# A change to a kernel

A Trainium2 kernel in Tile. Each change is traced through the code before it is run; then its result is given, and at the end why.

## The inputs

The reference program's inputs, by name, type and shape:

~~~text
x: float32 [16, 256, 256]
itok_B_0_6: int32 [16]
L0_cond_down_w: float32 [8, 256, 128]
L0_cond_down_b: float32 [8, 128]
L0_cond_up_w: float32 [8, 128, 256]
L0_cond_up_b: float32 [8, 256]
L0_cond_ln_g: float32 [8, 256]
L0_cond_ln_b: float32 [8, 256]
L0_ffn_gate_w: float32 [256, 8]
L0_ffn_gate_b: float32 [8]
L0_ffn_sh_w1: float32 [256, 1024]
L0_ffn_sh_b1: float32 [1024]
L0_ffn_sh_w2: float32 [1024, 256]
L0_ffn_sh_b2: float32 [256]
L0_ffn_ew1: float32 [8, 256, 1024]
L0_ffn_eb1: float32 [8, 1024]
L0_ffn_ew2: float32 [8, 1024, 256]
L0_ffn_eb2: float32 [8, 256]
~~~

## The kernel

This version passes the check below.

~~~python
from contextlib import ExitStack
import concourse.bass as bass
import concourse.tile as tile
from concourse import mybir
from concourse.bass import ds
from concourse.masks import make_identity
from concourse._compat import with_exitstack
F32 = mybir.dt.float32
F16 = mybir.dt.float16
BF16 = mybir.dt.bfloat16
I32 = mybir.dt.int32
AF = mybir.ActivationFunctionType
ALU = mybir.AluOpType
AX = mybir.AxisListType
PSUM = bass.MemoryType.PSUM
DRAM = bass.MemoryType.DRAM
P = 128
NB = 16
S = 256
D = 256
FF = 1024
E = 8
NT = NB * S
NTILE = NT // P
NC = FF // P
KC = D // P
BLK = 256
NBLK = (2 * NT + E * (BLK - 1)) // BLK
NDYN = NBLK - E
NV = E * NT + NDYN * BLK
NBUF = 3
GRP = 4
TG = 1024
PUMP = [0, 0, 0, 0] + [6] * 14
N_TAB = 1
MID = (0, 1, 2, 3, 4, 5)
O_W1 = 0
O_W2 = 2 * KC * FF
WCOLS = O_W2 + 2 * NC * D
TAILF = 12 + D
EXP_MASK = 0x7F800000
S_BITS = float((127 + 14 + 127) << 23)
R_BITS = float(14 << 23)
LN_EPS = 1e-5
RSQRT_SEED = float(0x5F3759DF)
@with_exitstack
def adapter_moe_kernel(
    ctx: ExitStack,
    tc: tile.TileContext,
    x: bass.AP,
    xT: bass.AP,
    ids: bass.AP,
    adp: bass.AP,
    rows: bass.AP,
    lngb: bass.AP,
    gate_w: bass.AP,
    gate_b: bass.AP,
    ew: bass.AP,
    eb2: bass.AP,
    sb2: bass.AP,
    out: bass.AP,
):
    nc = tc.nc
    keep = ctx.enter_context(tc.tile_pool(name="keep", bufs=1))
    hp = ctx.enter_context(tc.tile_pool(name="hp", bufs=2))
    dp = ctx.enter_context(tc.tile_pool(name="dp", bufs=1, space=DRAM))
    ps_a = ctx.enter_context(tc.tile_pool(name="ps_a", bufs=3, space=PSUM))
    ps_y = ctx.enter_context(tc.tile_pool(name="ps_y", bufs=2, space=PSUM))
    ps_t = ctx.enter_context(tc.tile_pool(name="ps_t", bufs=3, space=PSUM))
    scr = dp.tile([E, P, WCOLS], F16, tag="scr", name="scr")
    scrt = dp.tile([E, P, TAILF], F32, tag="scrt", name="scrt")
    xrow = dp.tile([NT, 2 * D], F16, tag="xrow", name="xrow")
    idx = dp.tile([NV, 1], I32, tag="idx", name="idx")
    yrow = dp.tile([2 * NT + NV, D], F32, tag="yrow", name="yrow")
    def const(shape, dt, name):
        return keep.tile(shape, dt, tag=name, name=name)
    base = const([P, NTILE, D], F32, "base")
    xlnT = const([P, NB, 2, KC, S], F16, "xlnT")
    wsh = const([P, WCOLS], F16, "wsh")
    tsh = const([P, 12], F32, "tsh")
    L = const([P, NTILE, E], F32, "L")
    oh = const([P, 2, NTILE, E], F32, "oh")
    m1 = const([P, NTILE], F32, "m1")
    sli = const([P, 2, NTILE], I32, "sli")
    tst = [const([P, TAILF], F32, f"tst{i}") for i in range(NBUF)]
    ident = const([P, P], F16, "ident")
    make_identity(nc, ident)
    def pow2_scales(m, s_bits, r_bits):
        n = m.shape[1]
        e = hp.tile([P, n], I32, tag=f"p2e{n}", name=f"p2e{n}")
        nc.vector.tensor_scalar(m, m, 1e-18, None, ALU.max)
        nc.vector.tensor_scalar(e, m.bitcast(I32), EXP_MASK, None, ALU.bitwise_and)
        nc.vector.tensor_scalar(s_bits.bitcast(I32), e, -1.0, S_BITS, ALU.mult, ALU.add)
        nc.vector.tensor_scalar(r_bits.bitcast(I32), e, R_BITS, None, ALU.subtract)
    def allmax(dst, src):
        nc.gpsimd.partition_all_reduce(dst, src, P, bass.bass_isa.ReduceOp.max)
    ids_sb = const([1, NB], I32, "ids_sb")
    nc.sync.dma_start(ids_sb, ids)
    gw32 = const([P, KC, E], F32, "gw32")
    nc.sync.dma_start(gw32, gate_w)
    gb_t = const([P, 32], F32, "gb_t")
    nc.sync.dma_start(gb_t, lngb)
    sb2_b = const([P, D], F32, "sb2_b")
    nc.sync.dma_start(sb2_b, sb2.partition_broadcast(P))
    gateb_b = const([P, E], F32, "gateb_b")
    nc.sync.dma_start(gateb_b, gate_b.partition_broadcast(P))
    amx0 = const([P, 3], F32, "amx0")
    nc.vector.tensor_reduce(amx0[:, 0:1], gb_t[:, 0:16], AX.X, ALU.max, apply_absolute_value=True)
    nc.vector.tensor_reduce(amx0[:, 1:2], gb_t[:, 16:32], AX.X, ALU.max, apply_absolute_value=True)
    nc.vector.tensor_reduce(amx0[:, 2:3], gw32, AX.XY, ALU.max, apply_absolute_value=True)
    amx = const([P, 3], F32, "amx")
    allmax(amx, amx0)
    hbound = const([P, 1], F32, "hbound")
    nc.vector.tensor_tensor(hbound, amx[:, 0:1], amx[:, 1:2], ALU.add)
    nc.vector.tensor_scalar(hbound, hbound, 256.0, None, ALU.mult)
    mx = const([P, 2], F32, "mx")
    nc.vector.tensor_scalar(mx[:, 0:1], amx[:, 0:1], 16.0, amx[:, 1:2], ALU.mult, ALU.add)
    nc.vector.tensor_copy(mx[:, 1:2], amx[:, 2:3])
    sx = const([P, 2], F32, "sx")
    rx = const([P, 2], F32, "rx")
    pow2_scales(mx, sx, rx)
    rlog = const([P, 1], F32, "rlog")
    nc.vector.tensor_tensor(rlog, rx[:, 0:1], rx[:, 1:2], ALU.mult)
    gw = const([P, 2, KC, E], F16, "gw")
    nc.vector.tensor_scalar(gw[:, 0], gw32, sx[:, 1:2], None, ALU.mult)
    nc.vector.scalar_tensor_tensor(
        gw[:, 1], gw32, sx[:, 1:2], gw[:, 0], ALU.mult, ALU.subtract
    )
    def rsqrt(pool, r, v):
        V = nc.vector
        t = pool.tile([P, 2], F32, tag="rs_t", name="rs_t")
        a = pool.tile([P, 2], F32, tag="rs_a", name="rs_a")
        ri = r.bitcast(I32)
        V.tensor_scalar(ri, v.bitcast(I32), 1, None, ALU.logical_shift_right)
        V.tensor_scalar(ri, ri, -1.0, RSQRT_SEED, ALU.mult, ALU.add)
        V.tensor_scalar(a, v, -0.5, None, ALU.mult)
        for _ in range(3):
            V.tensor_tensor(t, r, r, ALU.mult)
            V.tensor_tensor(t, t, a, ALU.mult)
            V.scalar_tensor_tensor(r, t, 1.5, r, ALU.add, ALU.mult)
    half = const([P, 2], F32, "half")
    nc.gpsimd.memset(half, 0.5)
    def mlp_steps(xin, w, tail, evac):
        hh = hp.tile([P, 2, NC, BLK], F16, tag="hh", name="hh")
        w1 = w[:, O_W1 : O_W1 + 2 * KC * FF].rearrange("p (l k f) -> p l k f", l=2, k=KC)
        w2 = w[:, O_W2 : O_W2 + 2 * NC * D].rearrange("p (l c d) -> p l c d", l=2, c=NC)
        st = {}
        def g1(c):
            if c % 4 == 0:
                st["h"] = hp.tile([P, 4, BLK], F32, tag="h32", name="h32")
            h32 = st["h"]
            pa = ps_a.tile([P, BLK], F32, tag="pa", name="pa")
            seq = [(wl, xl, k) for k in range(KC) for wl, xl in ((0, 0), (0, 1), (1, 0))]
            for i, (wl, xl, k) in enumerate(seq):
                nc.tensor.matmul(
                    pa,
                    w1[:, wl, k, c * P : (c + 1) * P],
                    xin[:, xl, k, :],
                    start=i == 0,
                    stop=i == len(seq) - 1,
                )
            nc.scalar.activation(
                h32[:, c % 4, :],
                pa,
                AF.Gelu_apprx_tanh,
                bias=tail[:, c : c + 1],
                scale=tail[:, 8:9],
            )
            if c % 4 == 3:
                hi = hh[:, 0, c - 3 : c + 1, :]
                nc.vector.tensor_scalar(hi, h32, tail[:, 9:10], None, ALU.mult)
                nc.vector.scalar_tensor_tensor(
                    hh[:, 1, c - 3 : c + 1, :], h32, tail[:, 9:10], hi, ALU.mult, ALU.subtract
                )
        def g2(c):
            if c == 0:
                st["py"] = ps_y.tile([P, 2, D], F32, tag="py", name="py")
            py = st["py"]
            t = c // 4
            seq = [
                (hl, wl, k)
                for k in range((c % 4) * 2, (c % 4) * 2 + 2)
                for hl, wl in ((0, 0), (0, 1), (1, 0))
            ]
            for i, (hl, wl, k) in enumerate(seq):
                mm = nc.tensor.matmul(
                    py[:, t, :],
                    hh[:, hl, k, t * P : (t + 1) * P],
                    w2[:, wl, k, :],
                    start=c % 4 == 0 and i == 0,
                    stop=c % 4 == 3 and i == len(seq) - 1,
                )
                last_mm[:] = [getattr(mm, "ins", mm)]
            if c == 7:
                evac(py)
        return g1, g2
    pend = []
    last_mm = []
    def unit_steps(unit):
        g1, g2 = unit
        prev = pend.pop() if pend else None
        pend.append(g2)
        for c in range(NC):
            g1(c)
            yield
            if prev is not None:
                prev(c)
                yield
    def run_unit(unit):
        for _ in unit_steps(unit):
            pass
    def flush():
        g2 = pend.pop()
        for c in range(NC):
            g2(c)
    def shared_unit(b):
        def evac(py):
            dst = base[:, 2 * b : 2 * b + 2, :]
            nc.vector.scalar_tensor_tensor(dst, py, tsh[:, 10:11], dst, ALU.mult, ALU.add)
        return mlp_steps(xlnT[:, b], wsh, tsh, evac)
    wst = []
    def alloc_wst(pool):
        i = len(wst)
        wst.append(pool.tile([P, WCOLS], F16, tag=f"wst{i}", name=f"wst{i}", bufs=1))
    def prep_load(e):
        wf = []
        for h, n in ((0, 2056), (1, 2048)):
            t = wp.tile([P, 2056], F32, tag="wf", name="wf", bufs=2)
            nc.sync.dma_start(t[:, 0:n], ew[e, :, h * 2056 : h * 2056 + n])
            wf.append(t)
        return wf
    def prep_scales(e, wf):
        m0 = wp.tile([P, 3], F32, tag="m0", name="m0")
        m = wp.tile([P, 3], F32, tag="m", name="m")
        sc = wp.tile([P, 3], F32, tag="sc", name="sc")
        tl = wp.tile([P, 12], F32, tag="tl", name="tl")
        rc = wp.tile([P, 3], F32, tag="rc", name="rc")
        for h in range(2):
            jk = wp.tile([P, 2048], BF16, tag="jk", name="jk", bufs=1)
            nc.scalar.activation(jk, wf[h][:, 0:2048], AF.Square, accum_out=m0[:, h : h + 1])
        nc.gpsimd.tensor_tensor(m0[:, 0:2], m0[:, 0:2], half, ALU.pow)
        nc.vector.tensor_reduce(
            m0[:, 2:3], wf[0][:, 2048:2056], AX.X, ALU.max, apply_absolute_value=True
        )
        allmax(m, m0)
        nc.vector.tensor_scalar(m[:, 2:3], m[:, 0:1], hbound, m[:, 2:3], ALU.mult, ALU.add)
        pow2_scales(m, sc, rc)
        nc.vector.tensor_copy(tl[:, 0:8], wf[0][:, 2048:2056])
        nc.vector.tensor_tensor(tl[:, 8:9], rx[:, 0:1], rc[:, 0:1], ALU.mult)
        nc.vector.tensor_copy(tl[:, 9:10], sc[:, 2:3])
        nc.vector.tensor_tensor(
            tl[:, 10:12],
            rc[:, 1:2].broadcast_to([P, 2]),
            rc[:, 2:3].broadcast_to([P, 2]),
            ALU.mult,
        )
        return wf, sc, tl
    def prep_split(e, st):
        wf, sc, tl = st
        w = wsh if e == E else wst[e % NBUF]
        tail = tsh if e == E else tst[e % NBUF]
        nc.vector.tensor_copy(tail[:, 0:12], tl)
        if e < E:
            nc.sync.dma_start(tail[:, 12 : 12 + D], eb2[e : e + 1, :].partition_broadcast(P))
        for h, o in ((0, O_W1), (1, O_W2)):
            hi, lo = w[:, o : o + 2048], w[:, o + 2048 : o + 4096]
            src, sp = wf[h][:, 0:2048], sc[:, h : h + 1]
            nc.scalar.activation(hi, src, AF.Copy, scale=sp)
            nc.vector.scalar_tensor_tensor(lo, src, sp, hi, ALU.mult, ALU.subtract)
    def store_split(e):
        for o in (O_W1, O_W2):
            nc.sync.dma_start(scr[e, :, o : o + 4096], wst[e % NBUF][:, o : o + 4096])
        nc.sync.dma_start(scrt[e], tst[e % NBUF])
    def prep_expert(e, wf):
        prep_split(e, prep_scales(e, wf))
    def adapter_load(ap, b):
        xt = ap.tile([P, 2, D], F32, tag="xt", name="xt", bufs=4)
        nc.sync.dma_start(xt, x[b * S : (b + 1) * S, :].rearrange("(t p) d -> p t d", p=P))
        xTt = ap.tile([P, KC, S], F32, tag="xTt", name="xTt")
        nc.sync.dma_start(xTt, xT[b])
        pid = nc.sync.value_load(ids_sb[0:1, b : b + 1], min_val=0, max_val=7)
        wa = ap.tile([P, 513], F32, tag="wa", name="wa")
        nc.sync.dma_start(wa, adp[ds(pid, 1)].rearrange("o p f -> (o p) f"))
        rw = ap.tile([P, 3, D], F32, tag="rw", name="rw", bufs=4)
        nc.sync.dma_start(
            rw.rearrange("p r d -> p (r d)"), rows[ds(pid, 1), :].partition_broadcast(P)
        )
        return xt, xTt, wa, rw
    def adapter_x(ap, loaded):
        xt, xTt, wa, rw = loaded
        y = ap.tile([P, 2, D], F32, tag="y", name="y", bufs=3)
        nc.gpsimd.tensor_tensor(y, xt, rw[:, 0:1, :].broadcast_to([P, 2, D]), ALU.add)
        return xt, xTt, wa, rw, y
    def adapter_y(ap, b, loaded):
        xt, xTt, wa, rw, y = loaded
        pz = ps_t.tile([P, S], F32, tag="pt", name="pz")
        for k in range(KC):
            nc.tensor.matmul(
                pz, wa[:, k * P : (k + 1) * P], xTt[:, k, :], start=k == 0, stop=k == KC - 1
            )
        zT = ap.tile([P, S], F32, tag="zT", name="zT")
        nc.scalar.activation(zT, pz, AF.Relu, bias=wa[:, 512:513])
        py = ps_t.tile([P, 2, D], F32, tag="pt", name="pya")
        for t in range(2):
            nc.tensor.matmul(
                py[:, t, :], zT[:, t * P : (t + 1) * P], wa[:, 256:512], start=True, stop=True
            )
        nc.vector.tensor_tensor(y, py, y, ALU.add)
        st = ap.tile([P, 2, 6], F32, tag="st", name="st")
        mv = ap.tile([P, 2, 2], F32, tag="mv", name="mv")
        for t in range(2):
            nc.vector.bn_stats(st[:, t, :], y[:, t, :])
            nc.vector.bn_aggr(mv[:, t, :], st[:, t, :])
        ve = ap.tile([P, 2], F32, tag="ve", name="ve")
        nc.vector.tensor_scalar(ve, mv[:, :, 1], LN_EPS, None, ALU.add)
        rstd = ap.tile([P, 2], F32, tag="rstd", name="rstd")
        rsqrt(ap, rstd, ve)
        return xt, rw, y, mv, rstd
    def adapter_ln(ap, b, st):
        xt, rw, y, mv, rstd = st
        xn = ap.tile([P, 2, D], F32, tag="xn", name="xn")
        for t in range(2):
            nc.vector.scalar_tensor_tensor(
                y[:, t, :], y[:, t, :], mv[:, t, 0:1], rw[:, 1, :], ALU.subtract, ALU.mult
            )
        for t in range(2):
            nc.vector.scalar_tensor_tensor(
                xn[:, t, :], y[:, t, :], rstd[:, t : t + 1], rw[:, 2, :], ALU.mult, ALU.add
            )
        hl = ap.tile([P, 2, 2, D], F16, tag="hl", name="hl")
        nc.scalar.activation(hl[:, :, 0, :], xn, AF.Copy, scale=sx[:, 0:1])
        nc.vector.scalar_tensor_tensor(
            hl[:, :, 1, :], xn, sx[:, 0:1], hl[:, :, 0, :], ALU.mult, ALU.subtract
        )
        nc.gpsimd.tensor_tensor(base[:, 2 * b : 2 * b + 2, :], xn, xt, ALU.add)
        nc.sync.dma_start(
            xrow[b * S : (b + 1) * S, :].rearrange("(t p) f -> p t f", p=P),
            hl.rearrange("p t l d -> p t (l d)"),
        )
        pt = ps_t.tile([P, 2, KC, S], F16, tag="pt", name="ptx")
        for t in range(2):
            for l in range(2):
                for k in range(KC):
                    nc.tensor.transpose(
                        pt[:, l, k, t * P : (t + 1) * P],
                        hl[:, t, l, k * P : (k + 1) * P],
                        ident,
                    )
        nc.scalar.activation(xlnT[:, b], pt, AF.Copy)
    def gate(b):
        pg = ps_t.tile([P, 2, E], F32, tag="pt", name="pg")
        for t in range(2):
            tok = slice(t * P, (t + 1) * P)
            seq = [(xl, wl, k) for k in range(KC) for xl, wl in ((0, 0), (0, 1), (1, 0))]
            for i, (xl, wl, k) in enumerate(seq):
                nc.tensor.matmul(
                    pg[:, t, :], xlnT[:, b, xl, k, tok], gw[:, wl, k, :],
                    start=i == 0, stop=i == len(seq) - 1,
                )
        nc.vector.scalar_tensor_tensor(
            L[:, 2 * b : 2 * b + 2, :], pg, rlog,
            gateb_b.unsqueeze(1).broadcast_to([P, 2, E]), ALU.mult, ALU.add,
        )
    def iota_f(n, name, base=0, step=1, cm=0, dt=F32):
        ti = const([P, n], I32, name + "_i")
        nc.gpsimd.iota(ti, pattern=[[step, n]], base=base, channel_multiplier=cm)
        if dt is I32:
            return ti
        tf = const([P, n], dt, name)
        nc.vector.tensor_copy(tf, ti)
        return tf
    rev8 = iota_f(E, "rev8", base=E, step=-1)
    vbase = iota_f(E, "vbase", step=NT)
    iota128 = iota_f(P, "iota128", dt=F16)
    iota_p = iota_f(1, "iota_p", cm=1)
    tokid = iota_f(2 * NTILE, "tokid", step=P, cm=1, dt=I32)
    ltri = const([P, P], F16, "ltri")
    nc.vector.tensor_scalar(ltri, iota128, iota_p, None, ALU.is_gt)
    ones = const([P, P], F16, "ones")
    nc.vector.memset(ones, 1.0)
    mc = const([P, NTILE // GRP + 1, E], F16, "mc")
    nc.vector.memset(mc[:, 0, :], 0.0)
    def route(rp, g):
        V = nc.vector
        j0 = g * GRP
        TJ = [P, GRP, E]
        js = slice(j0, j0 + GRP)
        rev_b = rev8.unsqueeze(1).broadcast_to(TJ)
        def rt(shape, dt, name):
            return rp.tile(shape, dt, tag=name, name=name)
        def first_max(src, m, o):
            i = rt([P, GRP], F32, "imax")
            t = rt(TJ, F32, "fm")
            V.tensor_reduce(m, src, AX.X, ALU.max)
            V.tensor_tensor(t, src, m.unsqueeze(2).broadcast_to(TJ), ALU.is_ge)
            V.tensor_tensor(t, t, rev_b, ALU.mult)
            V.tensor_reduce(i, t, AX.X, ALU.max)
            V.tensor_tensor(o, rev_b, i.unsqueeze(2).broadcast_to(TJ), ALU.is_equal)
        Lg = L[:, js, :]
        first_max(Lg, m1[:, js], oh[:, 0, js, :])
        L2 = rt(TJ, F32, "L2")
        V.scalar_tensor_tensor(L2, oh[:, 0, js, :], -3.0e38, Lg, ALU.mult, ALU.add)
        m2 = rt([P, GRP], F32, "m2")
        first_max(L2, m2, oh[:, 1, js, :])
        M = rt(TJ, F16, "M")
        V.tensor_tensor(M, oh[:, 0, js, :], oh[:, 1, js, :], ALU.add)
        pr = ps_t.tile(TJ, F32, tag="pt", name="pr")
        nc.tensor.matmul(pr, ltri, M, start=True, stop=False)
        for j in range(GRP - 1):
            n = GRP - 1 - j
            nc.tensor.matmul(
                pr[:, j + 1 :, :], ones, M[:, j : j + 1, :].broadcast_to([P, n, E]),
                start=False, stop=False,
            )
        nc.tensor.matmul(
            pr, ones, mc[:, g : g + 1, :].broadcast_to(TJ), start=False, stop=True
        )
        ms = rt([P, E], F32, "ms")
        V.tensor_reduce(ms, M.rearrange("p j e -> p e j"), AX.X, ALU.add)
        V.tensor_tensor(mc[:, g + 1, :], mc[:, g, :], ms, ALU.add)
        slot = rt(TJ, F32, "slot")
        V.tensor_tensor(slot, pr, vbase.unsqueeze(1).broadcast_to(TJ), ALU.add)
        t2 = rt([P, 2, GRP, E], F32, "t2")
        V.tensor_tensor(
            t2, oh[:, :, js, :], slot.unsqueeze(1).broadcast_to([P, 2, GRP, E]), ALU.mult
        )
        sl = rt([P, 2, GRP], F32, "sl")
        V.tensor_reduce(sl, t2, AX.X, ALU.add)
        V.tensor_copy(sli[:, :, js], sl)
        todo.extend((c, j) for j in range(j0, j0 + GRP) for c in range(2))
    todo = []
    def scatter_ids(n):
        for _ in range(min(n, len(todo))):
            c, j = todo.pop(0)
            ins = nc.gpsimd.indirect_dma_start(
                out=idx[:, :],
                out_offset=bass.IndirectOffsetOnAxis(ap=sli[:, c, j : j + 1], axis=0),
                in_=tokid[:, c * NTILE + j : c * NTILE + j + 1],
                in_offset=None,
            )
            apart("isc", ins)
    def apart(group, ins):
        ins = getattr(ins, "ins", ins)
        tc.declare_no_dep(ins, group=group, reason="rows of the scatters differ")
        tc.add_to_no_dep_group(group, ins)
    meta = const([P, 2, NDYN], I32, "meta")
    itab = const([P, 2, NBLK], I32, "itab")
    gtab = const([P, 2, NBLK], I32, "gtab")
    NTH = NT // BLK
    thr = iota_f(NTH, "thr", step=BLK)
    io8 = iota_f(E, "io8")
    ios = iota_f(NDYN, "ios")
    q1 = const([P, 1], F32, "q1")
    nc.vector.tensor_scalar(q1, iota_p, float(E), None, ALU.subtract)
    isdyn = const([P, 1], F32, "isdyn")
    nc.vector.tensor_scalar(isdyn, iota_p, float(E), None, ALU.is_ge)
    stat_row = const([P, 1], F32, "stat_row")
    nc.vector.tensor_scalar(stat_row, iota_p, float(E), float(NTH), ALU.is_lt, ALU.mult)
    nc.vector.tensor_tensor(stat_row, stat_row, iota_p, ALU.mult)
    vrow = const([P, E], F32, "vrow")
    nc.vector.tensor_scalar(vrow, vbase, 1.0 / BLK, 1.0, ALU.mult, ALU.add)
    ident32 = const([P, P], F32, "ident32")
    nc.vector.tensor_copy(ident32, ident)
    def block_table(rp):
        V = nc.vector
        def rt(shape, dt, name):
            return rp.tile(shape, dt, tag=name, name=name)
        pc = ps_t.tile([P, E], F32, tag="pt", name="pc")
        nc.tensor.matmul(pc, ones, mc[:, NTILE // GRP, :], start=True, stop=True)
        cnt = rt([P, E], F32, "cnt")
        V.tensor_copy(cnt, pc)
        c1 = rt([P, E, NTH], F32, "c1")
        V.tensor_tensor(
            c1,
            cnt.unsqueeze(2).broadcast_to([P, E, NTH]),
            thr.unsqueeze(1).broadcast_to([P, E, NTH]),
            ALU.is_gt,
        )
        nb = rt([P, E], F32, "nb")
        V.tensor_reduce(nb, c1[:, :, 1:], AX.X, ALU.add)
        ea = rt([P, E], F32, "ea")
        eb = rt([P, E], F32, "eb")
        V.tensor_copy(ea, nb)
        ends, dst = ea, eb
        for sh in (1, 2, 4):
            V.tensor_copy(dst[:, 0:sh], ends[:, 0:sh])
            V.tensor_tensor(dst[:, sh:], ends[:, sh:], ends[:, : E - sh], ALU.add)
            ends, dst = dst, ends
        off = rt([P, E], F32, "off")
        V.tensor_tensor(off, nb, ends, ALU.subtract)
        V.tensor_tensor(off, off, vrow, ALU.add)
        ce = rt([P, E], F32, "ce")
        ebp = rt([P, 1], F32, "ebp")
        row = rt([P, 1], F32, "row")
        inv = rt([P, 1], F32, "inv")
        rowi = rt([P, 1], I32, "rowi")
        V.tensor_scalar(ce, ends, q1, None, ALU.is_le)
        V.tensor_reduce(ebp, ce, AX.X, ALU.add)
        V.scalar_tensor_tensor(ce, io8, ebp, off, ALU.is_equal, ALU.mult)
        V.tensor_reduce(row, ce, AX.X, ALU.add)
        V.tensor_scalar(inv, ebp, float(E), float(E * NTH), ALU.is_equal, ALU.mult)
        V.tensor_tensor(row, row, inv, ALU.add)
        V.tensor_scalar(row, row, q1, isdyn, ALU.add, ALU.mult)
        V.tensor_scalar(row, row, stat_row, float(NV // BLK - 1), ALU.add, ALU.min)
        V.tensor_copy(rowi, row)
        itT = rt([P, BLK], I32, "itT")
        nc.gpsimd.indirect_dma_start(
            out=itT[:, :],
            out_offset=None,
            in_=idx.rearrange("(r c) o -> r (c o)", c=BLK),
            in_offset=bass.IndirectOffsetOnAxis(ap=rowi[:, 0:1], axis=0),
        )
        itf = rt([P, BLK], F32, "itf")
        V.tensor_copy(itf, itT)
        pi = ps_t.tile([P, 2, P], F32, tag="pt", name="pi")
        for t in range(2):
            nc.tensor.transpose(pi[:, t, :], itf[:, t * P : (t + 1) * P], ident32)
        V.tensor_copy(itab, pi[:, :, 0:NBLK])
        V.tensor_scalar(gtab, itab, NT - 1, None, ALU.bitwise_and)
        TD = [P, NDYN, E]
        c2 = rt(TD, F32, "c2")
        V.tensor_tensor(
            c2,
            ends.unsqueeze(1).broadcast_to(TD),
            ios.unsqueeze(2).broadcast_to(TD),
            ALU.is_le,
        )
        ext = rt([P, NBUF + NDYN], F32, "ext")
        V.tensor_copy(ext[:, 0:NBUF], io8[:, E - NBUF : E])
        V.tensor_reduce(ext[:, NBUF:], c2, AX.X, ALU.add)
        V.tensor_scalar(ext[:, NBUF:], ext[:, NBUF:], float(E - 1), None, ALU.min)
        chg = rt([P, NDYN], F32, "chg")
        V.tensor_tensor(chg, ext[:, NBUF:], ext[:, 0:NDYN], ALU.not_equal)
        V.tensor_copy(meta[:, 0, :], ext[:, NBUF:])
        V.tensor_copy(meta[:, 1, :], chg)
    w1t = const([P, NTILE], F32, "w1t")
    w2t = const([P, NTILE], F32, "w2t")
    def top2_weights(rp):
        V = nc.vector
        T8 = [P, NTILE, E]
        def rt(shape, name):
            return rp.tile(shape, F32, tag=name, name=name, bufs=1)
        tmp = rt(T8, "tmp")
        ex = rt(T8, "ex")
        V.tensor_tensor(tmp, L, m1.unsqueeze(2).broadcast_to(T8), ALU.subtract)
        nc.scalar.activation(ex, tmp, AF.Exp)
        rs = rt([P, NTILE], "rs")
        V.tensor_reduce(rs, ex, AX.X, ALU.add)
        V.reciprocal(rs, rs)
        pv = rt([P, 2, NTILE], "pv")
        for c in range(2):
            V.tensor_tensor(tmp, ex, oh[:, c], ALU.mult)
            V.tensor_reduce(pv[:, c, :], tmp, AX.X, ALU.add)
            V.tensor_tensor(pv[:, c, :], pv[:, c, :], rs, ALU.mult)
        den = rt([P, NTILE], "den")
        V.tensor_tensor(den, pv[:, 0, :], pv[:, 1, :], ALU.add)
        V.tensor_scalar(den, den, 1e-9, None, ALU.add)
        V.reciprocal(den, den)
        V.tensor_tensor(w1t, pv[:, 0, :], den, ALU.mult)
        V.tensor_tensor(w2t, pv[:, 1, :], den, ALU.mult)
    alloc_wst(keep)
    wp = ctx.enter_context(tc.tile_pool(name="wp", bufs=2))
    with tc.tile_pool(name="ap", bufs=2) as ap, tc.tile_pool(name="rp", bufs=1) as rp:
        fill = rp.tile([P, NV // P], I32, tag="fill", name="fill")
        nc.gpsimd.iota(fill, pattern=[[1, NV // P]], base=2 * NT, channel_multiplier=NV // P)
        nc.sync.dma_start(idx.rearrange("(p c) o -> p (c o)", p=P), fill)
        def shared_steps():
            for b in range(NB):
                for _ in unit_steps(shared_unit(b)):
                    yield False
                yield True
        fillers = shared_steps()
        def pump(n):
            for _ in range(n):
                next(fillers)
        def whole_unit():
            while not next(fillers, True):
                pass
        ld = {i: adapter_load(ap, i) for i in range(2)}
        ys = {}
        ld[0] = adapter_x(ap, ld[0])
        if True:
            for i in range(NB + 2):
                if i + 2 < NB:
                    ld[i + 2] = adapter_load(ap, i + 2)
                if i == 0:
                    wf = prep_load(E)
                if i + 1 < NB:
                    ld[i + 1] = adapter_x(ap, ld[i + 1])
                if i < NB:
                    ys[i] = adapter_y(ap, i, ld.pop(i))
                if i == 1:
                    prep_expert(E, wf)
                if i == 8:
                    prep_expert(0, prep_load(0))
                pump(PUMP[i] // 3)
                if 0 <= i - 1 < NB:
                    adapter_ln(ap, i - 1, ys.pop(i - 1))
                pump(PUMP[i] // 3)
                if 0 <= i - 2 < NB:
                    gate(i - 2)
                    if (2 * (i - 2) + 2) % GRP == 0:
                        route(rp, (2 * (i - 2) + 2) // GRP - 1)
                scatter_ids(5 if i < NB + 1 else 99)
                pump(PUMP[i] - 2 * (PUMP[i] // 3))
        block_table(rp)
        for _ in range(N_TAB):
            whole_unit()
    cp = ctx.enter_context(tc.tile_pool(name="cp", bufs=3))
    alloc_wst(cp)
    alloc_wst(cp)
    def block_gather(s):
        xg = cp.tile([P, 2, 2 * D], F16, tag="xg", name="xg", bufs=4)
        for t in range(2):
            nc.gpsimd.indirect_dma_start(
                out=xg[:, t, :],
                out_offset=None,
                in_=xrow[:, :],
                in_offset=bass.IndirectOffsetOnAxis(ap=gtab[:, t, s : s + 1], axis=0),
            )
        return xg
    def block_weights(s):
        q = s - E
        e = nc.sync.value_load(meta[0:1, 0, q : q + 1], min_val=0, max_val=E - 1)
        chg = nc.sync.value_load(meta[0:1, 1, q : q + 1], min_val=0, max_val=1)
        kw = dict(cond=chg, cond_hint=False)
        src = scr[ds(e, 1)].rearrange("o p f -> (o p) f")
        w = wst[s % NBUF]
        nc.sync.dma_start(tst[s % NBUF], scrt[ds(e, 1)].rearrange("o p f -> (o p) f"), **kw)
        for lo in (O_W1, O_W2):
            nc.sync.dma_start(w[:, lo : lo + 4096], src[:, lo : lo + 4096], **kw)
    def block_T(xg):
        pt = ps_t.tile([P, 2, KC, BLK], F16, tag="pt", name="ptg")
        for t in range(2):
            for l in range(2):
                for k in range(KC):
                    o = l * D + k * P
                    nc.tensor.transpose(
                        pt[:, l, k, t * P : (t + 1) * P], xg[:, t, o : o + P], ident
                    )
        xgT = cp.tile([P, 2, KC, BLK], F16, tag="xgT", name="xgT", bufs=2)
        nc.vector.tensor_copy(xgT, pt)
        return xgT
    def block_unit(s, xgT):
        tail = tst[s % NBUF]
        def evac(py):
            ysb = cp.tile([P, 2, D], F32, tag="ysb", name="ysb")
            nc.vector.scalar_tensor_tensor(
                ysb, py, tail[:, 10:11],
                tail[:, 12 : 12 + D].unsqueeze(1).broadcast_to([P, 2, D]),
                ALU.mult, ALU.add,
            )
            for t in range(2):
                ins = nc.gpsimd.indirect_dma_start(
                    out=yrow[:, :],
                    out_offset=bass.IndirectOffsetOnAxis(ap=itab[:, t, s : s + 1], axis=0),
                    in_=ysb[:, t, :],
                    in_offset=None,
                )
                apart("ysc", ins)
        return mlp_steps(xgT, wst[s % NBUF], tail, evac)
    def combine_load(g):
        yl = wst[g % NBUF].bitcast(F32).rearrange("p (c j d) -> p c j d", c=2, d=D)
        for c in range(2):
            r0 = c * NT + g * TG
            nc.sync.dma_start(
                yl[:, c], yrow[r0 : r0 + TG, :].rearrange("(j p) d -> p j d", p=P)
            )
        return yl
    def combine(b, yl):
        for t in range(2):
            j = 2 * b + t
            for c, w in ((0, w1t), (1, w2t)):
                nc.vector.scalar_tensor_tensor(
                    base[:, j, :], yl[:, c, j % (TG // P), :], w[:, j : j + 1], base[:, j, :],
                    ALU.mult, ALU.add,
                )
        nc.sync.dma_start(
            out[b * S : (b + 1) * S, :].rearrange("(t p) d -> p t d", p=P),
            base[:, 2 * b : 2 * b + 2, :],
        )
    def add_sb2(b):
        bb = base[:, 2 * b : 2 * b + 2, :]
        nc.gpsimd.tensor_tensor(bb, bb, sb2_b.unsqueeze(1).broadcast_to([P, 2, D]), ALU.add)
    with tc.manual_schedule(engines={mybir.EngineType.SP}):
        xg = {s: block_gather(s) for s in range(3)}
        prep_expert(1, prep_load(1))
        nxt = prep_load(2)
        store_split(0)
        store_split(1)
        nxt = prep_scales(2, nxt)
        xgT = {0: block_T(xg.pop(0))}
        for s in range(NBLK):
            if s + 3 < NBLK:
                xg[s + 3] = block_gather(s + 3)
            for n, _ in enumerate(unit_steps(block_unit(s, xgT.pop(s)))):
                if n == 6 and s + 1 < NBLK:
                    xgT[s + 1] = block_T(xg.pop(s + 1))
            e = s + 2
            if e < E:
                prep_split(e, nxt)
                if e + 1 < E:
                    wf = prep_load(e + 1)
                store_split(e)
                if e + 1 < E:
                    nxt = prep_scales(e + 1, wf)
            elif e < NBLK:
                block_weights(e)
            if s in MID:
                whole_unit()
            if s == 12:
                top2_weights(cp)
            if s > 12 and s - 13 < NB:
                add_sb2(s - 13)
        with tc.issue_after(last_mm[0]):
            for _ in fillers:
                pass
            flush()
            yl = {g: combine_load(g) for g in range(NBUF)}
            for b in range(NB):
                g = b * S // TG
                if b * S % TG == 0 and g not in yl:
                    yl[g] = combine_load(g)
                combine(b, yl[g])
def _layout(i):
    import numpy as np
    a = {k: np.asarray(v) for k, v in i.items()}
    x = a["x"]
    pre, ffn = "L0_cond_", "L0_ffn_"
    wd = a[pre + "down_w"].reshape(8, KC, P, P).transpose(0, 2, 1, 3).reshape(8, P, KC * P)
    adp = np.concatenate([wd, a[pre + "up_w"], a[pre + "down_b"][:, :, None]], axis=2)
    rows = np.concatenate([a[pre + "up_b"], a[pre + "ln_g"], a[pre + "ln_b"]], axis=1)
    lngb = np.concatenate(
        [a[pre + "ln_g"].reshape(P, 16), a[pre + "ln_b"].reshape(P, 16)], axis=1
    )
    w1 = np.concatenate([a[ffn + "ew1"], a[ffn + "sh_w1"][None]])
    w2 = np.concatenate([a[ffn + "ew2"], a[ffn + "sh_w2"][None]])
    b1 = np.concatenate([a[ffn + "eb1"], a[ffn + "sh_b1"][None]])
    n = E + 1
    ew = np.concatenate(
        [
            w1.reshape(n, KC, P, FF).transpose(0, 2, 1, 3).reshape(n, P, KC * FF),
            b1.reshape(n, NC, P).transpose(0, 2, 1),
            w2.reshape(n, NC, P, D).transpose(0, 2, 1, 3).reshape(n, P, NC * D),
        ],
        axis=2,
    )
    return {
        "x": x.reshape(NT, D),
        "xT": x.reshape(NB, S, KC, P).transpose(0, 3, 2, 1),
        "ids": a["itok_B_0_6"].reshape(1, NB),
        "adp": adp,
        "rows": rows,
        "lngb": lngb,
        "gate_w": a[ffn + "gate_w"].reshape(KC, P, E).transpose(1, 0, 2),
        "gate_b": a[ffn + "gate_b"].reshape(1, E),
        "ew": ew,
        "eb2": a[ffn + "eb2"],
        "sb2": a[ffn + "sh_b2"].reshape(1, D),
    }
def kernel(**inputs):
    import numpy as _np
    import concourse.bacc as _bacc
    import concourse.tile as _tile
    from concourse import mybir as _mybir
    from concourse.bass_utils import run_bass_kernel_spmd as _run
    nc = _bacc.Bacc("TRN2", target_bir_lowering=False, num_devices=1)
    arrays, args = {}, []
    for name, a in _layout(inputs).items():
        a = _np.ascontiguousarray(a)
        arrays[f"in_{name}_dram"] = a
        args.append(
            nc.dram_tensor(
                f"in_{name}_dram", a.shape, _mybir.dt.from_np(a.dtype), kind="ExternalInput"
            ).ap()
        )
    args.append(nc.dram_tensor("out_0_dram", (NT, D), F32, kind="ExternalOutput").ap())
    with _tile.TileContext(nc) as tc:
        adapter_moe_kernel(tc, *args)
    r = _run(nc, [arrays], core_ids=[0])
    return r.results[0]["out_0_dram"].reshape(NB, S, D)
~~~

## The check

Each version is built for the chip and then run in the instruction-level simulator with its race detector on. The run must end, and the outputs must be finite and agree with the reference within bounds. A version can fail by a data race, a semaphore race, a deadlock, NaN or inf, wrong values, a read of memory that it has not written, or a refusal by the build. The simulator fills memory that was never written with NaN and refuses most reads of bytes that still belong to an earlier tile. Tile gives a tile its slot at its first write; tiles of one tag take their slots in the order in which the code first writes them, while other ready work may be reordered; a deadlock over slots is found when the kernel is built.

## Change 1, to the kernel above

~~~diff
--- before.py
+++ after.py
@@ -31,7 +31,9 @@
 NBUF = 3
 GRP = 4
 TG = 1024
-PUMP = [0, 0, 0, 0] + [6] * 14
+FILL = [(0, 0, 0, 0)] * 5 + [(1, 2, 2, 2)] * 12 + [(2, 2, 2, 2)] * 3
+P0_AT = 9
+N_ACT = 8
 N_TAB = 1
 MID = (0, 1, 2, 3, 4, 5)
 O_W1 = 0
@@ -140,7 +142,7 @@
             V.scalar_tensor_tensor(r, t, 1.5, r, ALU.add, ALU.mult)
     half = const([P, 2], F32, "half")
     nc.gpsimd.memset(half, 0.5)
-    def mlp_steps(xin, w, tail, evac):
+    def mlp_steps(xin, w, tail, evac, act_hi=False):
         hh = hp.tile([P, 2, NC, BLK], F16, tag="hh", name="hh")
         w1 = w[:, O_W1 : O_W1 + 2 * KC * FF].rearrange("p (l k f) -> p l k f", l=2, k=KC)
         w2 = w[:, O_W2 : O_W2 + 2 * NC * D].rearrange("p (l c d) -> p l c d", l=2, c=NC)
@@ -168,7 +170,10 @@
             )
             if c % 4 == 3:
                 hi = hh[:, 0, c - 3 : c + 1, :]
-                nc.vector.tensor_scalar(hi, h32, tail[:, 9:10], None, ALU.mult)
+                if act_hi:
+                    nc.scalar.activation(hi, h32, AF.Copy, scale=tail[:, 9:10])
+                else:
+                    nc.vector.tensor_scalar(hi, h32, tail[:, 9:10], None, ALU.mult)
                 nc.vector.scalar_tensor_tensor(
                     hh[:, 1, c - 3 : c + 1, :], h32, tail[:, 9:10], hi, ALU.mult, ALU.subtract
                 )
@@ -213,11 +218,11 @@
         g2 = pend.pop()
         for c in range(NC):
             g2(c)
-    def shared_unit(b):
+    def shared_unit(b, act_hi=False):
         def evac(py):
             dst = base[:, 2 * b : 2 * b + 2, :]
             nc.vector.scalar_tensor_tensor(dst, py, tsh[:, 10:11], dst, ALU.mult, ALU.add)
-        return mlp_steps(xlnT[:, b], wsh, tsh, evac)
+        return mlp_steps(xlnT[:, b], wsh, tsh, evac, act_hi)
     wst = []
     def alloc_wst(pool):
         i = len(wst)
@@ -229,7 +234,7 @@
             nc.sync.dma_start(t[:, 0:n], ew[e, :, h * 2056 : h * 2056 + n])
             wf.append(t)
         return wf
-    def prep_scales(e, wf):
+    def prep_scales_steps(e, wf, st):
         m0 = wp.tile([P, 3], F32, tag="m0", name="m0")
         m = wp.tile([P, 3], F32, tag="m", name="m")
         sc = wp.tile([P, 3], F32, tag="sc", name="sc")
@@ -238,11 +243,13 @@
         for h in range(2):
             jk = wp.tile([P, 2048], BF16, tag="jk", name="jk", bufs=1)
             nc.scalar.activation(jk, wf[h][:, 0:2048], AF.Square, accum_out=m0[:, h : h + 1])
+            yield
         nc.gpsimd.tensor_tensor(m0[:, 0:2], m0[:, 0:2], half, ALU.pow)
         nc.vector.tensor_reduce(
             m0[:, 2:3], wf[0][:, 2048:2056], AX.X, ALU.max, apply_absolute_value=True
         )
         allmax(m, m0)
+        yield
         nc.vector.tensor_scalar(m[:, 2:3], m[:, 0:1], hbound, m[:, 2:3], ALU.mult, ALU.add)
         pow2_scales(m, sc, rc)
         nc.vector.tensor_copy(tl[:, 0:8], wf[0][:, 2048:2056])
@@ -254,8 +261,9 @@
             rc[:, 2:3].broadcast_to([P, 2]),
             ALU.mult,
         )
-        return wf, sc, tl
-    def prep_split(e, st):
+        st.extend((wf, sc, tl))
+        yield
+    def prep_split_steps(e, st):
         wf, sc, tl = st
         w = wsh if e == E else wst[e % NBUF]
         tail = tsh if e == E else tst[e % NBUF]
@@ -266,13 +274,28 @@
             hi, lo = w[:, o : o + 2048], w[:, o + 2048 : o + 4096]
             src, sp = wf[h][:, 0:2048], sc[:, h : h + 1]
             nc.scalar.activation(hi, src, AF.Copy, scale=sp)
+            yield
             nc.vector.scalar_tensor_tensor(lo, src, sp, hi, ALU.mult, ALU.subtract)
+            yield
+    def prep_scales(e, wf):
+        st = []
+        for _ in prep_scales_steps(e, wf, st):
+            pass
+        return st
+    def prep_split(e, st):
+        for _ in prep_split_steps(e, st):
+            pass
+    def prep_steps(e, wf):
+        st = []
+        yield from prep_scales_steps(e, wf, st)
+        yield from prep_split_steps(e, st)
     def store_split(e):
         for o in (O_W1, O_W2):
             nc.sync.dma_start(scr[e, :, o : o + 4096], wst[e % NBUF][:, o : o + 4096])
         nc.sync.dma_start(scrt[e], tst[e % NBUF])
     def prep_expert(e, wf):
-        prep_split(e, prep_scales(e, wf))
+        for _ in prep_steps(e, wf):
+            pass
     def adapter_load(ap, b):
         xt = ap.tile([P, 2, D], F32, tag="xt", name="xt", bufs=4)
         nc.sync.dma_start(xt, x[b * S : (b + 1) * S, :].rearrange("(t p) d -> p t d", p=P))
@@ -291,7 +314,7 @@
         y = ap.tile([P, 2, D], F32, tag="y", name="y", bufs=3)
         nc.gpsimd.tensor_tensor(y, xt, rw[:, 0:1, :].broadcast_to([P, 2, D]), ALU.add)
         return xt, xTt, wa, rw, y
-    def adapter_y(ap, b, loaded):
+    def adapter_z(ap, loaded):
         xt, xTt, wa, rw, y = loaded
         pz = ps_t.tile([P, S], F32, tag="pt", name="pz")
         for k in range(KC):
@@ -300,16 +323,23 @@
             )
         zT = ap.tile([P, S], F32, tag="zT", name="zT")
         nc.scalar.activation(zT, pz, AF.Relu, bias=wa[:, 512:513])
+        return zT
+    def adapter_up(loaded, zT):
+        wa = loaded[2]
         py = ps_t.tile([P, 2, D], F32, tag="pt", name="pya")
         for t in range(2):
             nc.tensor.matmul(
                 py[:, t, :], zT[:, t * P : (t + 1) * P], wa[:, 256:512], start=True, stop=True
             )
+        return py
+    def adapter_stats(ap, loaded, py):
+        xt, xTt, wa, rw, y = loaded
         nc.vector.tensor_tensor(y, py, y, ALU.add)
         st = ap.tile([P, 2, 6], F32, tag="st", name="st")
         mv = ap.tile([P, 2, 2], F32, tag="mv", name="mv")
         for t in range(2):
             nc.vector.bn_stats(st[:, t, :], y[:, t, :])
+        for t in range(2):
             nc.vector.bn_aggr(mv[:, t, :], st[:, t, :])
         ve = ap.tile([P, 2], F32, tag="ve", name="ve")
         nc.vector.tensor_scalar(ve, mv[:, :, 1], LN_EPS, None, ALU.add)
@@ -329,14 +359,19 @@
             )
         hl = ap.tile([P, 2, 2, D], F16, tag="hl", name="hl")
         nc.scalar.activation(hl[:, :, 0, :], xn, AF.Copy, scale=sx[:, 0:1])
+        nc.gpsimd.tensor_tensor(base[:, 2 * b : 2 * b + 2, :], xn, xt, ALU.add)
+        return xn, hl
+    def adapter_lo(b, st):
+        xn, hl = st
         nc.vector.scalar_tensor_tensor(
             hl[:, :, 1, :], xn, sx[:, 0:1], hl[:, :, 0, :], ALU.mult, ALU.subtract
         )
-        nc.gpsimd.tensor_tensor(base[:, 2 * b : 2 * b + 2, :], xn, xt, ALU.add)
         nc.sync.dma_start(
             xrow[b * S : (b + 1) * S, :].rearrange("(t p) f -> p t f", p=P),
             hl.rearrange("p t l d -> p t (l d)"),
         )
+    def adapter_T(b, st):
+        hl = st[1]
         pt = ps_t.tile([P, 2, KC, S], F16, tag="pt", name="ptx")
         for t in range(2):
             for l in range(2):
@@ -380,7 +415,7 @@
     nc.vector.memset(ones, 1.0)
     mc = const([P, NTILE // GRP + 1, E], F16, "mc")
     nc.vector.memset(mc[:, 0, :], 0.0)
-    def route(rp, g):
+    def route_top(rp, g):
         V = nc.vector
         j0 = g * GRP
         TJ = [P, GRP, E]
@@ -404,6 +439,17 @@
         first_max(L2, m2, oh[:, 1, js, :])
         M = rt(TJ, F16, "M")
         V.tensor_tensor(M, oh[:, 0, js, :], oh[:, 1, js, :], ALU.add)
+        ms = rt([P, E], F32, "ms")
+        V.tensor_reduce(ms, M.rearrange("p j e -> p e j"), AX.X, ALU.add)
+        V.tensor_tensor(mc[:, g + 1, :], mc[:, g, :], ms, ALU.add)
+        return M
+    def route_slots(rp, g, M):
+        V = nc.vector
+        j0 = g * GRP
+        TJ = [P, GRP, E]
+        js = slice(j0, j0 + GRP)
+        def rt(shape, dt, name):
+            return rp.tile(shape, dt, tag=name, name=name)
         pr = ps_t.tile(TJ, F32, tag="pt", name="pr")
         nc.tensor.matmul(pr, ltri, M, start=True, stop=False)
         for j in range(GRP - 1):
@@ -415,9 +461,6 @@
         nc.tensor.matmul(
             pr, ones, mc[:, g : g + 1, :].broadcast_to(TJ), start=False, stop=True
         )
-        ms = rt([P, E], F32, "ms")
-        V.tensor_reduce(ms, M.rearrange("p j e -> p e j"), AX.X, ALU.add)
-        V.tensor_tensor(mc[:, g + 1, :], mc[:, g, :], ms, ALU.add)
         slot = rt(TJ, F32, "slot")
         V.tensor_tensor(slot, pr, vbase.unsqueeze(1).broadcast_to(TJ), ALU.add)
         t2 = rt([P, 2, GRP, E], F32, "t2")
@@ -566,7 +609,7 @@
         nc.sync.dma_start(idx.rearrange("(p c) o -> p (c o)", p=P), fill)
         def shared_steps():
             for b in range(NB):
-                for _ in unit_steps(shared_unit(b)):
+                for _ in unit_steps(shared_unit(b, act_hi=b < N_ACT)):
                     yield False
                 yield True
         fillers = shared_steps()
@@ -576,48 +619,74 @@
         def whole_unit():
             while not next(fillers, True):
                 pass
-        ld = {i: adapter_load(ap, i) for i in range(2)}
-        ys = {}
-        ld[0] = adapter_x(ap, ld[0])
-        if True:
-            for i in range(NB + 2):
-                if i + 2 < NB:
-                    ld[i + 2] = adapter_load(ap, i + 2)
-                if i == 0:
-                    wf = prep_load(E)
+        preps = iter(())
+        def prep(n):
+            for _ in range(n):
+                next(preps, None)
+        ld, zT, py, ys, hl, M = {}, {}, {}, {}, {}, {}
+        ET = mybir.EngineType
+        with tc.manual_schedule(engines={ET.PE, ET.Activation, ET.DVE, ET.SP}):
+            for i in range(3):
+                ld[i] = adapter_load(ap, i)
+            ld[0] = adapter_x(ap, ld[0])
+            preps = prep_steps(E, prep_load(E))
+            for i in range(NB + 4):
+                f = FILL[i]
+                if i + 3 < NB:
+                    ld[i + 3] = adapter_load(ap, i + 3)
                 if i + 1 < NB:
                     ld[i + 1] = adapter_x(ap, ld[i + 1])
+                if i == P0_AT:
+                    prep(99)
+                    preps = prep_steps(0, prep_load(0))
+                if 0 <= i - 2 < NB:
+                    adapter_T(i - 2, hl[i - 2])
+                pump(f[0])
                 if i < NB:
-                    ys[i] = adapter_y(ap, i, ld.pop(i))
-                if i == 1:
-                    prep_expert(E, wf)
-                if i == 8:
-                    prep_expert(0, prep_load(0))
-                pump(PUMP[i] // 3)
+                    zT[i] = adapter_z(ap, ld[i])
                 if 0 <= i - 1 < NB:
-                    adapter_ln(ap, i - 1, ys.pop(i - 1))
-                pump(PUMP[i] // 3)
+                    hl[i - 1] = adapter_ln(ap, i - 1, ys.pop(i - 1))
+                pump(f[1])
+                prep(1)
                 if 0 <= i - 2 < NB:
                     gate(i - 2)
-                    if (2 * (i - 2) + 2) % GRP == 0:
-                        route(rp, (2 * (i - 2) + 2) // GRP - 1)
-                scatter_ids(5 if i < NB + 1 else 99)
-                pump(PUMP[i] - 2 * (PUMP[i] // 3))
-        block_table(rp)
+                if i < NB:
+                    py[i] = adapter_up(ld[i], zT.pop(i))
+                if 0 <= i - 1 < NB:
+                    adapter_lo(i - 1, hl[i - 1])
+                pump(f[2])
+                prep(1)
+                if i < NB:
+                    ys[i] = adapter_stats(ap, ld.pop(i), py.pop(i))
+                b = i - 2
+                if 0 <= b < NB and (2 * b + 2) % GRP == 0:
+                    g = (2 * b + 2) // GRP - 1
+                    M[g] = route_top(rp, g)
+                pump(f[3])
+                prep(1)
+                b = i - 3
+                if 0 <= b < NB and (2 * b + 2) % GRP == 0:
+                    g = (2 * b + 2) // GRP - 1
+                    route_slots(rp, g, M.pop(g))
+                scatter_ids(99)
+            prep(99)
+            block_table(rp)
         for _ in range(N_TAB):
             whole_unit()
     cp = ctx.enter_context(tc.tile_pool(name="cp", bufs=3))
     alloc_wst(cp)
     alloc_wst(cp)
+    last_gather = []
     def block_gather(s):
         xg = cp.tile([P, 2, 2 * D], F16, tag="xg", name="xg", bufs=4)
         for t in range(2):
-            nc.gpsimd.indirect_dma_start(
+            ins = nc.gpsimd.indirect_dma_start(
                 out=xg[:, t, :],
                 out_offset=None,
                 in_=xrow[:, :],
                 in_offset=bass.IndirectOffsetOnAxis(ap=gtab[:, t, s : s + 1], axis=0),
             )
+        last_gather[:] = [getattr(ins, "ins", ins)]
         return xg
     def block_weights(s):
         q = s - E
@@ -682,7 +751,7 @@
     def add_sb2(b):
         bb = base[:, 2 * b : 2 * b + 2, :]
         nc.gpsimd.tensor_tensor(bb, bb, sb2_b.unsqueeze(1).broadcast_to([P, 2, D]), ALU.add)
-    with tc.manual_schedule(engines={mybir.EngineType.SP}):
+    with tc.manual_schedule(engines={ET.SP}):
         xg = {s: block_gather(s) for s in range(3)}
         prep_expert(1, prep_load(1))
         nxt = prep_load(2)
@@ -711,7 +780,8 @@
             if s == 12:
                 top2_weights(cp)
             if s > 12 and s - 13 < NB:
-                add_sb2(s - 13)
+                with tc.issue_after(last_gather[0]):
+                    add_sb2(s - 13)
         with tc.issue_after(last_mm[0]):
             for _ in fillers:
                 pass
~~~

### Trace

1. Hunks in order.
- Constants: `PUMP` becomes `FILL` (20 rows), with `P0_AT = 9` and `N_ACT = 8`.
- `mlp_steps` and `shared_unit`: `act_hi` moves the write of `hh[:, 0]` to ScalarE for b < 8.
- `prep_scales_steps`, `prep_split_steps`, `prep_steps`: generators over the tags wf, jk, m0, m, sc, tl and rc.
- `adapter_y` splits into `adapter_z`, `adapter_up` and `adapter_stats` (tag pt: pz, pya).
- `adapter_ln` splits off `adapter_lo` and `adapter_T` (hl, xrow, ptx, xlnT).
- `route` splits into `route_top` and `route_slots`, and the `mc` update moves ahead of `pr`.
- Main loop: `manual_schedule` on PE, ACT, DVE and SP, three loads ahead, NB + 4 trips, `scatter_ids(99)`.
- `last_gather` is recorded, and `add_sb2` goes under `issue_after`.

2. Meaning of `manual_schedule`. Its code is not printed. The name and its use on SP indicate that the listed queues keep program order, and the trace takes it that way. SP, PE, ACT and DVE then all run in written order in the first phase.

3. Slots in the pool `ap` (bufs=2). `xt` and `rw` have `bufs=4`, and `y` has `bufs=3`. These two lines take the pool default of 2:
`xTt = ap.tile([P, KC, S], F32, tag="xTt", name="xTt")`
`wa = ap.tile([P, 513], F32, tag="wa", name="wa")`
The prologue now runs `for i in range(3): ld[i] = adapter_load(ap, i)`. The third load needs a third xTt slot and a third wa slot.

4. What frees those slots? xTt0 is released after the matmuls of `adapter_z(0)` on PE. wa0 is released after `adapter_z(0)`, its Relu bias read, and `adapter_up(0)`. The SP order is load 0, load 1, xt2, xTt2 (waits on z(0)), wa2 (waits on up(0)), rw2, `prep_load(E)`, then at i=0 load 3. A wait for a slot is a deadlock only if the release depends on something behind it.

5. Trip i=0. `adapter_z(0)` needs wa0 and xTt0, both loaded first, so PE runs it. On ACT the Relu for zT0 comes first. `pump(0)` emits nothing. `prep(1)` then puts the Square of `wf[0]` on ACT, after the Relu. `adapter_up(0)` on PE needs only zT0 and wa0, so it runs and frees wa0. SP passes wa2 and rw2 and issues both wf loads (tag wf, bufs=2, both free). The Square runs. No cycle forms on this trip.

6. Load 3 is written at i=0. xt3 takes the fourth slot. xTt3 waits on z(1), and wa3 waits on up(1). On PE these follow up(0) directly, since `adapter_T` and `gate` start at i=2. On ACT, Relu zT1 sits behind the two Squares from trip 0 (prep steps 1 and 2), whose wf loads precede load 3 on SP. Step 3 puts the pow on Pool, the reduce on DVE and `allmax` on Pool. All of these inputs are already issued, so trip 1 proceeds.

7. General trip i. Load i+3 needs xt(i−1) released by `adapter_ln(i-1)`'s Pool add, rw(i−1) released by `adapter_ln(i-1)`, xTt(i+1) released by z(i+1), and wa(i+1) released by up(i+1). So SP stalls at the top of trip i until PE has done z and up of trip i+1. Which SP instructions written later in trip i does PE need before that point? The candidate is the xrow store in `adapter_lo(i-1)`, which reads `hl`.

8. The tag hl has 2 slots. hl(b) is first written in trip b+1 and read by `adapter_T(b)` in trip b+2 and by the xrow store in trip b+1. In trip i+1, `adapter_ln(i)` writes hl(i) on ACT and needs hl(i−2) released. Its store was written in trip i−1, ahead of load i+3 on SP, but behind load i+2, which waits on up(i). up(i) needs only trip i work. hl(i−1), written in trip i, needs the store of hl(i−3) from trip i−2, behind load i+1, which waits on up(i−1). The chain always points backwards by one trip, so hl alone gives no cycle.

9. Trip 9, `P0_AT`. The SP order is load 12, then `prep_load(0)`. Load 12 contains xTt12, which waits on z(10), and wa12, which waits on up(10). `prep(99)` finishes expert E, whose 8 steps were already done by trip 2, so the wf slots are free. The new `preps` is then stepped inside trip 9:
`pump(f[1])`, `prep(1)` emits `nc.scalar.activation(jk, wf[h][:, 0:2048], AF.Square, ...)` on ACT.
This Square needs the wf load of expert 0.

10. Is there a cycle?
- The Square in trip 9 on ACT waits on the wf DMA.
- The wf DMA on SP sits behind wa12.
- wa12 needs the slot of wa10, since wa11 holds the other slot.
- wa10 is released after the Relu `bias=wa[:, 512:513]` of z(10) on ACT and after up(10), which reads zT10 from that Relu.
- That Relu is written in trip 10, behind the trip 9 Square on ACT. The Trainium skill, "PSUM — Partial Sum Buffer", states that the ScalarE queue is strict FIFO.

The loop closes: Square(9), wf load, wa12, Relu(10), Square(9). The earlier stall at xTt12 adds a second loop. z(10) on PE is behind `adapter_T(8)` and the trip 9 shared-unit matmuls. Those need `pa` slots (bufs=3), which are freed by Gelus queued behind the same Square. In the old code only two loads ran ahead and no order was fixed in this phase. The cycle is over slots and fixed order, so it does not depend on timing.

11. Tag pt (3 slots), trips 2 to 8. The order is ptx, pz, pg, pya, pr. Each is freed by an ACT or DVE reader written in the same trip. pya(i) is read in `adapter_stats(i)`, before the next trip's pg. This closes.

12. `M` has bufs=1. route_top(g) runs at odd trip i, route_slots(g) at i+1, and route_top(g+1) at i+2, so each M is read before the next is written. `mc[:, g]` and `mc[:, g + 1]` are disjoint, and `pr` still reads row g. The last group, g=7, is b=15, with top at i=17 and slots at i=18, inside `range(20)`.

13. Pump count. The total is 12·7 + 3·8 = 108 steps. Unit 0 yields 8+1 and later units 16+1, so unit 6 is in progress at the end. Unit 0 starts at i=5, after xlnT[0] (i=2) and wsh (trip 2). Unit b starts well after xlnT[b]. After this come 1 + 6 whole units, and the rest are drained at the end.

14. `act_hi`: an ACT Copy with a `[P,1]` fp32 scale, fp32 SBUF in and fp16 SBUF out, which is a legal form. `tail[:, 9:10]` is written in `prep_split_steps(E)` earlier. For `add_sb2`, `last_gather` is set before s=13, the edge stays on Pool and points backwards, and addition into `base` is ordered by tile dependencies.

15. Weighing. The one fault found is the cycle of step 10, formed at trip 9 by the two-slot `wa` and `xTt` tags under a three-deep prefetch, with SP and ACT held in order. It rests on the reading of `manual_schedule` in step 2. No other fault precedes it. The forecast is a deadlock, reported when the kernel is built.

Verdict before the run: it deadlocks (chance of passing: 7 in 100).

### Result

The version deadlocked.

~~~text
DeadlockException: Deadlock detected!
Tile wa_1386 (needed by I-1387, InstDMACopy from kernel.py::306) is waiting for a slot of tag 'wa' (without tag= or offset=, a tile's tag is its name) of pool 'ap' (bufs=2); all of that tag's slots are held by wa_1058, wa_1216.
If the tiles on a line above must be live at the same time, raise bufs= for their tag or give some of them another tag.
  line 848, in kernel: with _tile.TileContext(nc) as tc:
~~~

## Trying a fix

Step 10 of the trace found this cycle: `wa_1386` is likely wa12, written at line 306 by I-1387, and `wa_1058` and `wa_1216` are likely wa10 and wa11. A repair must put expert 0's wf loads ahead of load 12 on SP, which costs no SBUF.

~~~diff
--- before.py
+++ after.py
@@ -633,11 +633,11 @@
             for i in range(NB + 4):
                 f = FILL[i]
+                if i == P0_AT:
+                    prep(99)
+                    preps = prep_steps(0, prep_load(0))
                 if i + 3 < NB:
                     ld[i + 3] = adapter_load(ap, i + 3)
                 if i + 1 < NB:
                     ld[i + 1] = adapter_x(ap, ld[i + 1])
-                if i == P0_AT:
-                    prep(99)
-                    preps = prep_steps(0, prep_load(0))
                 if 0 <= i - 2 < NB:
                     adapter_T(i - 2, hl[i - 2])
~~~

The wf loads now sit behind load 11 only, whose wa11 waits for `adapter_up` of trip 9. The Relu of trip 9 precedes the first Square on ACT, and the matmuls before that `adapter_up` need only earlier ACT work. The loop is open, and load 12 may still wait for trip 10. Tile counts and space are unchanged. A later fault in the table or expert phase, hidden by this build stop, remains the main risk, though none was found. Chance of passing: 80 in 100.

The patched version passed the check.

The run confirms the cure for the check; the patched version was not run on a chip. It gives up load 12's place ahead of the `wf` loads, and load 12 still waits for trip 10. "A repair must put" is false: by the code, `bufs=3` on `wa` would also open the loop, not run. "Behind load 11 only" is false too: trip 8's `xrow` store lies between.

## Why change 1 failed

A tile takes its slot at its first write, as the check states, and keeps it until its last use, read or write, has finished. A queue in fixed order lets nothing behind a waiting instruction pass. `manual_schedule`, whose code is not printed, evidently holds SP and ScalarE so. The passing kernel had the same two-slot `wa` line, but only two loads ran ahead and this phase had no fixed order.

On a chip. The build stops while the instructions are being ordered, so no program exists and nothing reaches a chip.

The trace in hindsight. Steps 9 and 10 decided it. Step 2 guessed the meaning of the unprinted `manual_schedule`, and both runs fit the guess.

Step 10's "The earlier stall at xTt12 adds a second loop" through `pa` is false. Between the Square and z(10) lie pump steps 32 to 36: g2(2), g1(3), g2(3), g1(4), g2(4). Only two of these take `pa`, which has three slots. In `pt`, pya and ptx are held and pz takes the third slot. So z(10)'s matmuls run, `xTt` 12 loads, and SP stops at `wa`. Neither the failing nor the patched version has that loop.

Step 13's "1 + 6 whole units" is false as well: 14 of unit 6's 17 steps are already pumped, so the first `whole_unit()` only finishes unit 6. Nothing in the forecast rests on it.

To carry over. When a change deepens a prefetch while fixing queue order, compare each loaded tag's `bufs` with the number of loads ahead. Where a load must wait for a later trip's reader, check every DMA queued behind it for a consumer that must run before that reader, by queue order or through other waits.
